# A change to a kernel

A Trainium2 kernel in raw Bass. Each change is traced through the code before it is run; then its result is given, and at the end why.

## The inputs

The reference program's inputs, by name, type and shape:

~~~text
x: float32 [1, 128, 512]
ctx_2048: float32 [1, 12544, 512]
L0_xattn_q_w: float32 [512, 512]
L0_xattn_q_b: float32 [512]
L0_xattn_k_w: float32 [512, 512]
L0_xattn_k_b: float32 [512]
L0_xattn_v_w: float32 [512, 512]
L0_xattn_v_b: float32 [512]
L0_xattn_k_img_w: float32 [512, 512]
L0_xattn_k_img_b: float32 [512]
L0_xattn_v_img_w: float32 [512, 512]
L0_xattn_v_img_b: float32 [512]
L0_xattn_o_w: float32 [512, 512]
L0_xattn_o_b: float32 [512]
L0_xattn_norm_q_w: float32 [512]
L0_xattn_norm_k_w: float32 [512]
L0_xattn_norm_k_img_w: float32 [512]
L0_attn_wq_codes: float32 [512, 2048]
L0_attn_wq_scales: float32 [16, 2048]
L0_attn_bq: float32 [2048]
L0_attn_wk_codes: float32 [512, 2048]
L0_attn_wk_scales: float32 [16, 2048]
L0_attn_bk: float32 [2048]
L0_attn_wv_codes: float32 [512, 2048]
L0_attn_wv_scales: float32 [16, 2048]
L0_attn_bv: float32 [2048]
L0_attn_wo_codes: float32 [2048, 512]
L0_attn_wo_scales: float32 [64, 512]
L0_attn_bo: float32 [512]
L0_ffn_gate_w: float32 [32, 512]
L0_ffn_gate_bias: float32 [32]
L0_ffn_w1: float32 [32, 512, 256]
L0_ffn_w2: float32 [32, 256, 512]
L0_ffn_w3: float32 [32, 512, 256]
L0_ffn_shared_gate: float32 [512, 512]
L0_ffn_shared_up: float32 [512, 512]
L0_ffn_shared_down: float32 [512, 512]
~~~

## The kernel

This version passes the check below. Parts that the changes do not touch are left out, as marked.

~~~python
import concourse.bass as bass
from concourse import mybir
from contextlib import ExitStack
F32 = mybir.dt.float32
F32R = mybir.dt.float32r
ALU = mybir.AluOpType
ACT = mybir.ActivationFunctionType
AX = mybir.AxisListType
P = 128
D = 512
DC = D // P
NH, HD = 16, 32
HC = P // HD
NK = 12544
IMG = 257
GK = 512
GT = GK // P
IT = 3
CD = DC // 2
NPOS = 7
TXT0 = IMG - 1
NG = 1 + (NK - TXT0) // GK
assert TXT0 + (NG - 1) * GK == NK and (IT - 1) * P < IMG <= IT * P
SH, SD = 16, 128
# ... lines 25 to 38 left out
def program(nc, t, out):
    ctx = ExitStack()
    with ctx:
# ... lines 42 to 46 left out
        def semaphore(name):
            return ctx.enter_context(nc.semaphore(name))
# ... lines 49 to 59 left out
        NST = 3
        stk = sb("k_stack", 64 * KB, [P, NH, GK], F32R)
        q_st = [sb(f"q_stack{i}", (96 + 8 * i) * KB, [P, NH, P], F32R) for i in range(2)]
# ... lines 63 to 82 left out
        PT_AT = (184, 186, 188, 174, 198, 200, 202, 204)
        NPT = len(PT_AT)
        pt_sb = [sb(f"pt{i}", at * KB, [P, GK]) for i, at in enumerate(PT_AT)]
        k_bias = [sb(f"k_bias{i}", at * KB, [P, D]) for i, at in enumerate((200, 190))]
        ot_sb = sb("ot_sb", 102 * KB, [P, D])
# ... lines 88 to 91 left out
        ident = sb("ident", 206 * KB, [P, P])
        small = sb("small", 206 * KB + 512, [P, 256])
        cols = iter(range(0, 256, 16))
        nm = [small[:, c:c + NH] for c in (next(cols), next(cols))]
        nm_init, ngm, dm, al = (small[:, c:c + NH] for c in (next(cols), next(cols), next(cols), next(cols)))
        ls = [small[:, c:c + NH] for c in (next(cols), next(cols))]
# ... lines 98 to 103 left out
        rl = small[:, 192:192 + NH]
# ... lines 105 to 109 left out
        TA = 3 * P
# ... lines 111 to 134 left out
        ynt_hi, ynt_lo = (sb(f"ynt_{n}", at * KB, [P, D], F32R) for n, at in (("hi", 200), ("lo", 202)))
# ... lines 136 to 150 left out
        x3t_hi, x3t_lo = (sb(f"x3t_{n}", at * KB, [P, D], F32R) for n, at in (("hi", 192), ("lo", 194)))
# ... lines 152 to 158 left out
        score, sc, gw = (rt[:, i, :] for i in range(3))
# ... lines 160 to 165 left out
        ps = [ctx.enter_context(nc.psum_tensor(f"ps{i}", [P, 512], F32)) for i in range(8)]
        ps_a, ps_t, ps_pt, ps_o = ps[0:2], ps[2], (ps[3], ps[7]), ps[4]
        ps_s = ps[5:7]
        NS = len(ps_s)
        ps_q = (*ps_pt, *ps_s)
# ... lines 171 to 178 left out
        e_dve = semaphore("dve_chain")
        e_lnx, e_lnxt, e_lnxc = semaphore("x_normed"), semaphore("x_normed_t"), semaphore("x_normed_t_stored")
        e_qp, e_qb, e_qsq = semaphore("q_projected"), semaphore("q_biased"), semaphore("q_squared")
        e_q3 = semaphore("q_repeated")
# ... lines 183 to 188 stand in the diff
        e_tt = semaphore("weight_sums")
        e_sum, e_ahi, e_ab = semaphore("key_sums"), semaphore("block_hi"), semaphore("block_split")
        e_pp, e_kpre = semaphore("product_done"), semaphore("first_product_biased")
        e_u2, e_p5 = semaphore("sum_copied"), semaphore("fifth_product_copied")
        e_chi, e_clo = semaphore("cx_hi"), semaphore("cx_lo")
        e_kp, e_vp = semaphore("k_projected"), semaphore("v_projected")
        e_kb, e_sq, e_r, e_kn = semaphore("k_biased"), semaphore("k_squared"), semaphore("k_rms"), semaphore("k_normed")
        e_kt, e_khi, e_klo, e_v = semaphore("k_transposed"), semaphore("kt_hi"), semaphore("kt_lo"), semaphore("v_stored")
        e_stk = [[semaphore(f"keys_stacked{i}_{j}") for j in range(HC)] for i in range(2)]
        e_qk = semaphore("scores")
        e_gm, e_nm, e_exp = semaphore("group_max"), semaphore("running_max"), semaphore("exp")
        e_pta = semaphore("pt_stored_by_scalar")
        e_pt, e_pte, e_pv = semaphore("p_transposed"), semaphore("pt_stored"), semaphore("pv_batch")
        e_dm, e_al, e_l1, e_l2 = semaphore("max_step"), semaphore("alpha"), semaphore("l_scaled"), semaphore("l_added")
        e_osc, e_oc, e_ot, e_oadd = semaphore("o_scaled"), semaphore("ot_stored"), semaphore("o_transposed"), semaphore("o_added")
# ... lines 204 to 219 left out
        e_ss, e_smax, e_sexp, e_sn = semaphore("self_scores"), semaphore("self_max"), semaphore("self_exp"), semaphore("self_normed")
# ... lines 221 to 246 left out
            return (loop or 1 <= s < NG), (loop or s + 1 < NG), (loop or 1 <= s <= NG), (loop or s >= 2)
        NPROD = NPOS * 3 * CD
        SLOTS = NH // 2
# ... lines 250 to 256 stand in the diff
        def score_bank(s, h):
            return (*ps_s, *ps_a)[h % 4] if draining(s, h) else ps_s[h % NS]
# ... lines 259 to 265 stand in the diff
            if not loop and s == 1:
                return 0, IMG
            if not loop and s == 2:
# ... lines 269 to 278 left out
        def _(eng):
            def load_weight(i):
                eng.dma_start(stage[i][:, :, :], wview(t[W_NAMES[i] + "_wt"])).then_inc(e_w[i], 16)
            def load(g, p):
                at = p * CD * P
                first = TXT0 + (g - 1) * GK + at if isinstance(g, int) else bass.ds(g * GK + (TXT0 - GK + at), CD * P)
                keys = slice(first, first + CD * P) if isinstance(g, int) else first
                eng.dma_start(cx[:, :, at:at + CD * P], cxt[:, :, keys]).then_inc(e_c[p], 16)
            def stack(p, image):
                keys = slice(0, IMG + 1 if image else GK)
                for j in range(HC):
                    for r, part in enumerate((kt_hi, kt_lo, kt_hi)):
                        eng.dma_start(stk[r * HD:(r + 1) * HD, p * NH // 2 + j:(p + 1) * NH // 2:HC, keys].bitcast(F32),
                                      part[j * HD:(j + 1) * HD, CD * p:CD * (p + 1), keys].bitcast(F32)).then_inc(e_stk[p][j], 16)
# ... lines 293 to 321 left out
            def step(eng, s, m, loop=False):
                cur, nxt, score, _ = parts(s, loop)
                if score:
# ... lines 325 to 327 left out
                    else:
                        eng.wait_ge(e_qk, (s - 1) * NH)
# ... lines 330 to 341 left out
                if 1 <= s < NG:
                    load_next(s)
                    eng.wait_ge(e_klo, s * GT + GT)
                    if score:
                        eng.wait_ge(e_qk, s * NH - NH // 2)
# ... lines 347 to 368 left out
            eng.wait_ge(e_pv, (NG - 1) * (NH // HC))
            load_matrix("k")
            eng.wait_ge(e_qk, NG * NH)
            load_matrix("v")
            eng.wait_ge(e_pv, NG * (NH // HC))
# ... lines 374 to 397 left out
        def _(eng):
            sel = row_ones[:, :, :]
            eng.memset(sel, 0.0).then_inc(e_pool, 1)
            eng.memset(ident[:, :], 0.0).then_inc(e_pool, 1)
# ... lines 402 to 477 left out
            def step(eng, s, m, loop=False):
                cur, nxt, _, _ = parts(s, loop)
# ... lines 480 to 503 left out
                def split_first(p):
                    free(p, 1)
                    tile1 = cx[:, :, 2 * p * P:(2 * p + 1) * P].rearrange("p (i c) k -> p i c k", i=2)
                    hi, lo = (blk[:, 0:2, part, :].rearrange("p i (c k) -> p i c k", c=CD) for part in range(2))
# ... lines 508 to 569 left out
                if s in (NG - 1, NG):
                    eng.wait_ge(e_al, s - 1)
                    eng.wait_ge(e_oadd, s - 2)
                    o3 = o_st[1][:, :].rearrange("p (h d) -> p h d", h=NH)
                    eng.tensor_tensor(o3, o3, al.unsqueeze(2).broadcast_to((P, NH, HD)), ALU.mult).then_inc(e_osc, 1)
# ... lines 575 to 591 left out
            eng.tensor_scalar(rstd_neg, rstd, -1.0, None, ALU.mult).then_inc(e_rs, 1)
        @block.scalar
        def _(eng):
            copy, exp, square = ACT.Copy, ACT.Exp, ACT.Square
# ... lines 596 to 632 left out
            def stack_queries(i, lo, hi):
                for c in range(lo, hi):
                    eng.wait_ge(e_qt, i * DC + c + 1)
                    eng.activation(q_st[i][0:NST * HD, c * HC:(c + 1) * HC, :],
                                   ps_q[c][0:NST * HD, :].rearrange("p (j q) -> p j q", j=HC), copy).then_inc(e_qst, 1)
            def square_keys(g, j, n):
                eng.wait_ge(e_kb, g * GT + j + 1)
                if g or j:
                    eng.wait_ge(e_sq, g * GT + j)
                eng.activation(squares[:, :], kb[KB_OF[j]][:, :], square, scale=D ** -0.5,
                               accum_out=k_ss[:, j:j + 1]).then_inc(e_sq, n)
            def scale_keys(g, j, n):
                eng.wait_ge(e_r, g * GT + j + 1)
                eng.activation(kb[KB_OF[j]][:, :], kb[KB_OF[j]][:, :], copy, scale=k_r[:, j:j + 1]).then_inc(e_kn, n)
            def keys_high(g, j, n):
                eng.wait_ge(e_kt, g * GT + j + 1)
                eng.activation(kt_hi[:, :, j * P:(j + 1) * P],
                               ps_t[:, :].rearrange("p (c k) -> p c k", c=DC), copy).then_inc(e_khi, n)
            def image():
# ... lines 652 to 660 left out
                eng.activation(q_sq[:, :], qf[:, :], square, scale=D ** -0.5, accum_out=q_ss).then_inc(e_qsq, 1)
# ... lines 662 to 664 left out
                scale_keys(0, *IMAGE_TILES[0])
                split_weight(2)
                square_keys(0, *IMAGE_TILES[1])
                keys_high(0, *IMAGE_TILES[0])
                square_keys(0, *IMAGE_TILES[2])
                scale_keys(0, *IMAGE_TILES[1])
                scale_keys(0, *IMAGE_TILES[2])
                keys_high(0, *IMAGE_TILES[1])
# ... lines 673 to 675 left out
                eng.activation(q_thrice[1][:, :, :].rearrange("p h (r d) -> p h r d", r=NST),
                               qf[:, :].rearrange("p (h d) -> p h d", h=NH).unsqueeze(2).broadcast_to((P, NH, NST, HD)),
                               copy).then_inc(e_q3, 1)
                keys_high(0, *IMAGE_TILES[2])
# ... lines 680 to 690 left out
            def step(eng, s, m, loop=False):
                cur, nxt, score, end = parts(s, loop)
                g = s - 1
                par = m % 2
                lo, hi = mask(s, loop)
                if not loop and s == 0:
                    image()
                    plain_values(0)
                    square_keys(1, 0, 1)
                    plain_values(1)
                    scale_keys(1, 0, 1)
                    split_weight(8)
# ... lines 703 to 714 stand in the diff
                    dst, done = ((u2_sb, e_u2), (p5_sb, e_p5))[i - 2]
                    eng.wait_ge(e_pp, s * (2 * NPOS) + (NPOS * p + i + 1))
                    if loop or s > 0:
# ... lines 718 to 731 stand in the diff
                def store_attention():
                    eng.wait_ge(e_pv, (s - 2) * (NH // HC) + NH // HC - (1 if s > NG else 0))
                    if s > 2:
                        eng.wait_ge(e_ot, s - 2)
                    if s <= NG:
                        eng.activation(ot_sb[:, :], ps_o[:, :], copy).then_inc(e_oc, 1)
                    else:
                        eng.activation(ot_sb[:, 0:TA], ps_o[:, 0:TA], copy).then_inc(e_oc, 1)
                        eng.wait_ge(e_pv, NG * (NH // HC))
                        eng.activation(ot_sb[:, TA:], ps_s[0][:, 0:P], copy).then_inc(e_oc, 1)
                def slot(j):
                    p, kk = j // (SLOTS // 2) - 1, j % (SLOTS // 2)
                    more = nxt if p == 0 else cur
                    if more and kk == 2:
                        store_product(p, 2)
                    if cur and j == 1:
                        square_keys(s, SQUARE_AT[j], 1)
# ... lines 749 to 755 stand in the diff
                        square_keys(s, SQUARE_AT[j], 1)
                    if cur and j in KT_AT:
                        if j == KT_AT[0]:
                            stacked_last()
                        keys_high(s, KT_AT.index(j), 1)
                    if score:
                        exponential(2 * j)
                    if more and kk == 2:
                        store_product(p, 3)
                    if score:
                        exponential(2 * j + 1)
                    if cur and j in SCALE_AT:
# ... lines 768 to 799 stand in the diff
                if i % NB == 0:
                    eng.wait_ge(e_wl[QKV[i // NB]], 16)
                if i == NWH - 1:
                    eng.wait_ge(e_ap, 1)
                elif i >= NWH:
# ... lines 805 to 808 left out
            eng.activation(xnt[:, 0:TA], ps_t[:, 0:TA], copy).then_inc(e_atc, 1)
            eng.wait_ge(e_at, 2)
            eng.activation(xnt[:, TA:], ps_s[0][:, 0:P], copy).then_inc(e_atc, 1)
# ... lines 812 to 814 left out
            eng.activation(ynt_hi[:, :], ps_t[:, :], copy).then_inc(e_lntc, 1)
# ... lines 816 to 828 left out
            for b in range(NB):
                eng.wait_ge(e_smax, b + 1)
                for i in range(HB):
                    h = b * HB + i
                    eng.activation(sp[:, h * P:(h + 1) * P], ps_sc[b][:, i * P:(i + 1) * P], exp,
                                               bias=s_nb[:, h:h + 1], scale=SD ** -0.5, accum_out=s_sum[:, h:h + 1]).then_inc(e_sexp, 1)
# ... lines 835 to 854 left out
            eng.activation(x3t[:, :], ps_t[:, :], copy).then_inc(e_lntc, 1)
            eng.activation(x3t_hi[:, :], ps_t[:, :], copy).then_inc(e_x3hi, 1)
            eng.wait_ge(e_lg, 1)
            eng.wait_ge(e_rs, 5)
            eng.activation(score, ps_lg[:, 0:NE], exp, scale=rstd_neg).then_inc(e_lge, 1)
# ... lines 860 to 870 left out
        def _(eng):
            n_dve = [0]
            def chain(ins):
                n_dve[0] += 1
                ins.then_inc(e_dve, 1)
                eng.wait_ge(e_dve, n_dve[0])
            n_centered = iter((2, 3))
            def center(dst, src):
# ... lines 879 to 881 left out
                eng.tensor_scalar(dst, src, mv[:, 0:1], None, ALU.subtract).then_inc(e_ln, 1)
            def split_weight(i):
# ... lines 884 to 891 left out
                eng.tensor_tensor(dst, whole, high.bitcast(F32), ALU.subtract).then_inc(e_wlo, 1)
# ... lines 893 to 897 left out
            eng.tensor_tensor(row_lo[:, :], row_sb[:, :], row_hi[:, :].bitcast(F32), ALU.subtract).then_inc(e_rowo, 1)
            eng.wait_ge(e_rs, 1)
            eng.tensor_scalar(ln_x[:, :], x_sb[:, :], mv[:, 0:1], rstd, ALU.subtract, ALU.mult).then_inc(e_lnx, 1)
# ... lines 901 to 903 left out
            def queries_low(i, lo, hi):
                low = slice((NST - 1) * HD, NST * HD)
                for c in range(lo, hi):
                    heads = q_st[i][low, c * HC:(c + 1) * HC, :]
                    eng.wait_ge(e_qst, i * DC + c + 1)
                    eng.tensor_tensor(heads, ps_q[c][low, :].rearrange("p (j q) -> p j q", j=HC), heads.bitcast(F32),
                                      ALU.subtract).then_inc(e_qlo, 1)
            def keys_low(g, j, n):
                part = slice(j * P, (j + 1) * P)
                eng.wait_ge(e_khi, g * GT + j + 1)
                eng.tensor_tensor(kt_lo[:, :, part], ps_t[:, :].rearrange("p (c k) -> p c k", c=DC),
                                  kt_hi[:, :, part].bitcast(F32), ALU.subtract).then_inc(e_klo, n)
            def image():
# ... lines 917 to 921 left out
                eng.tensor_tensor(qf[:, :], ps_s[0][:, :], q_rows[:, 0, :], ALU.add).then_inc(e_qb, 1)
# ... lines 923 to 929 left out
                eng.tensor_tensor(q_thrice[0][:, :, :].rearrange("p h (r d) -> p h r d", r=NST), by_stack(qn[:, :]),
                                  by_stack(q_rows[:, 2, :]), ALU.mult).then_inc(e_qh, 1)
# ... lines 932 to 936 left out
                eng.tensor_tensor(qf[:, :], qn[:, :], q_rows[:, 3, :], ALU.mult).then_inc(e_qh, 1)
# ... lines 938 to 954 left out
            def step(eng, s, m, loop=False):
                cur, nxt, score, end = parts(s, loop)
                g = s - 1
                par = m % 2
                lo, hi = mask(s, loop)
# ... lines 960 to 982 left out
                def values(p, k):
                    v = v_second[par][k] if p < 0 else v_first[(m + 1) % 3][k]
                    done(s, p, 4 if k else 5)
                    if k:
                        eng.wait_ge(e_p5, s * 2 + p)
                        if loop or s >= 2:
                            eng.wait_ge(e_pv, (s - 1) * (NH // HC))
# ... lines 990 to 1001 stand in the diff
                    old = nm_init if (not loop and s in (1, 2)) else nm[par]
                    eng.wait_ge(e_qk, g * NH + h + 1)
                    eng.tensor_reduce(ngm[:, h:h + 1], score_bank(s, h)[:, lo:hi], AX.X, ALU.max, negate=True).then_inc(e_gm, 1)
                    eng.wait_ge(e_gm, g * NH + h + 1)
                    eng.tensor_tensor(nm[1 - par][:, h:h + 1], ngm[:, h:h + 1], old[:, h:h + 1], ALU.min).then_inc(e_nm, 1)
                    if h == NH - 1:
                        eng.wait_ge(e_nm, g * NH + NH)
# ... lines 1009 to 1014 stand in the diff
                        eng.wait_ge(e_l2, (s - 2))
                        eng.wait_ge(e_oadd, (s - 2))
# ... lines 1017 to 1022 stand in the diff
                    if not loop and s == NG + 1:
                        eng.wait_ge(e_img, 3)
# ... lines 1025 to 1030 stand in the diff
                        eng.tensor_tensor(o3, o3, al.unsqueeze(2).broadcast_to((P, NH, HD)), ALU.mult).then_inc(e_osc, 1)
                def add_attention():
                    eng.wait_ge(e_ot, (s - 2) + 1)
                    eng.wait_ge(e_osc, (s - 2) + 1)
                    if not loop and s == NG + 1:
                        for i, (src, part) in enumerate(((ps_t[:, 0:TA], slice(0, TA)), (ps_s[1][:, 0:P], slice(TA, D)))):
                            n = (part.stop - part.start) // HD
                            heads = rl[:, part.start // HD:part.stop // HD].unsqueeze(2).broadcast_to((P, n, HD))
                            dst = o_st[0][:, part]
                            eng.wait_ge(e_ot, NG + i)
                            chain(eng.tensor_tensor(dst.rearrange("p (h d) -> p h d", h=n), src.rearrange("p (h d) -> p h d", h=n),
                                                    heads, ALU.mult))
                            eng.tensor_tensor(dst, dst, o_st[1][:, part], ALU.add).then_inc(e_osum, 1)
                    else:
                        eng.tensor_tensor(o_st[st][:, :], ps_t[:, :], o_st[st][:, :], ALU.add).then_inc(e_oadd, 1)
                def slot(j):
                    p, kk = j // (SLOTS // 2) - 1, j % (SLOTS // 2)
                    more = nxt if p == 0 else cur
                    if cur and j == 0 and s > 1:
                        second_key_tile(s - 1, 0)
                    if cur and j == 4:
                        second_key_tile(s, -1)
                    if s == 1 and j == 1:
                        eng.wait_ge(e_wlo, 9)
                    if more and kk == 1:
                        first_key_tile(p)
                    if more and kk == 3:
# ... lines 1058 to 1070 stand in the diff
                        first_key_tile_started(p)
                    if more and kk == 3:
# ... lines 1073 to 1106 stand in the diff
                eng.tensor_tensor(self_block(weight_lo, i), self_block(weight, i), weight_hi[i % NWH][:, :, :].bitcast(F32),
                                  ALU.subtract).then_inc(e_slo, 1)
            self_low(0)
            self_low(1)
# ... lines 1111 to 1115 left out
            def add_bias(n, b):
                part = qkv[n][:, b * 512:(b + 1) * 512]
                eng.wait_ge(e_bias[n], 16)
                eng.wait_ge(e_pj, NB * QKV.index(n) + b + 1)
                eng.wait_ge(e_rs, 3)
                eng.scalar_tensor_tensor(part, ps_pj[b % 2][:, :], rstd, part, ALU.mult, ALU.add).then_inc(e_pjb, 1)
            eng.wait_ge(e_lntc, 1)
            eng.tensor_tensor(ynt_lo[:, :], ps_t[:, :], ynt_hi[:, :].bitcast(F32), ALU.subtract).then_inc(e_ylo, 1)
# ... lines 1124 to 1128 left out
            chain(eng.tensor_tensor(x1[:, :], x1[:, :], bo_row[:, :], ALU.add))
            add_bias("v", 0)
            for b in range(NB):
# ... lines 1132 to 1134 left out
                chain(eng.tensor_reduce(s_max[:, hs], bank, AX.X, ALU.max))
                eng.tensor_scalar(s_nb[:, hs], s_max[:, hs], -SD ** -0.5, None, ALU.mult).then_inc(e_smax, 1)
            self_low(3 * NB - 1)
            for b in range(NB):
# ... lines 1139 to 1142 left out
                chain(eng.reciprocal(s_rec[:, hs], s_sum[:, hs]))
                part = sp[:, b * 512:(b + 1) * 512].rearrange("p (h k) -> p h k", h=HB)
                eng.tensor_tensor(part, part, s_rec[:, hs].unsqueeze(2).broadcast_to((P, HB, P)), ALU.mult).then_inc(e_sn, 1)
            def up_low(n):
                eng.wait_ge(e_13hi, n + 1)
                eng.tensor_tensor(w13_lo[n % 2][:, :, :], slot[n % NR][:, 0:DC, :], w13_hi[n % 2][:, :, :].bitcast(F32),
                                  ALU.subtract).then_inc(e_13lo, 1)
            def down_low(n):
                eng.wait_ge(e_2hi, n + 1)
                eng.tensor_tensor(w2_lo[n % 2][:, :, :], slot[n % NR][:, DC:, :], w2_hi[n % 2][:, :, :].bitcast(F32),
                                  ALU.subtract).then_inc(e_2lo, 1)
# ... lines 1154 to 1160 left out
            eng.tensor_tensor(x3t_lo[:, :], ps_t[:, :], x3t_hi[:, :].bitcast(F32), ALU.subtract).then_inc(e_x3lo, 1)
# ... lines 1162 to 1191 left out
            eng.tensor_scalar(gw, gw, wrec, RSCALE, ALU.mult, ALU.mult).then_inc(e_gw, 1)
            eng.wait_ge(e_gw, 1)
            for n in range(NX):
# ... lines 1195 to 1198 left out
                eng.scalar_tensor_tensor(m_h[n % 2][:, :], ps_h[n % 2][:, NF:2 * NF], g, m_a[n % 2][:, :],
                                         ALU.mult, ALU.mult).then_inc(e_hid, 1)
# ... lines 1201 to 1206 left out
                eng.tensor_tensor(m_lo[n % 2][:, :], ps_ht[n % 2][:, 0:NF], m_hi[n % 2][:, :].bitcast(F32),
                                  ALU.subtract).then_inc(e_mlo, 1)
# ... lines 1209 to 1211 left out
        def _(eng):
            def transposes(dst, src, n=DC):
                for c in range(n):
                    last = eng.transpose(dst[:, c * P:(c + 1) * P], src[:, c * P:(c + 1) * P], ident[:, :])
                return last
# ... lines 1217 to 1247 left out
            def image():
# ... lines 1249 to 1259 left out
                def transpose_keys(j):
                    eng.wait_ge(e_kn, j + 1)
                    if j:
                        eng.wait_ge(e_klo, j)
                    transposes(ps_t, kb[j]).then_inc(e_kt, IMAGE_TILES[j][1])
# ... lines 1265 to 1296 left out
            def step(eng, s, m, loop=False):
                cur, nxt, score, end = parts(s, loop)
                g = s - 1
                par = m % 2
                qi = 0 if (not loop and s == 1) else 1
# ... lines 1302 to 1304 left out
                def begin(p, i):
# ... lines 1306 to 1311 left out
                    elif i == 1:
                        eng.wait_ge(e_kb, before)
                    elif i == 2:
                        eng.wait_ge(e_kpre, s * 2 + p)
                    elif i == 3:
                        eng.wait_ge(e_kb, before + 1)
                    elif i == 4:
                        eng.wait_ge(e_u2, s * 2 + p)
                    elif i == 5:
# ... lines 1321 to 1323 left out
                def products_of_pair(p, kk):
                    for at in range(*PROD[kk:kk + 2]):
                        i, x = divmod(at, 3 * CD)
# ... lines 1327 to 1334 left out
                def transpose_keys(j):
                    eng.wait_ge(e_kn, s * GT + j + 1)
                    if j == 0 and (loop or s > 2):
                        eng.wait_ge(e_oadd, (s - 2))
# ... lines 1339 to 1346 stand in the diff
                        eng.wait_ge(e_kb if h == 10 else e_v, NG * GT)
                    elif draining(s, h) and (s, h) not in ((NG - 1, 8), (NG - 1, 9)):
                        eng.wait_ge(e_exp, g * NH + h + 1 - 4)
# ... lines 1350 to 1359 stand in the diff
                            go, ho = behind(gp, hp, 2)
                            dve = stored_by_dve(go, ho)
# ... lines 1362 to 1369 stand in the diff
                            eng.wait_ge(e_oc, gp)
                    c = hp // HC
                    back = s - gp
# ... lines 1373 to 1387 stand in the diff
                    eng.wait_ge(e_oc, (s - 2) + 1)
                    if cur:
                        eng.wait_ge(e_klo, s * GT + GT)
                    transposes(ps_t, ot_sb).then_inc(e_ot, 1)
                def slot(j):
                    p, kk = j // (SLOTS // 2) - 1, j % (SLOTS // 2)
# ... lines 1394 to 1400 stand in the diff
                        transpose_attention()
                    if score:
                        products_of_queries(2 * j)
                        products_of_queries(2 * j + 1)
                    if j in PV_AT and (score if j == PV_AT[1] else end):
                        for c in range(NH // HC // 2):
# ... lines 1407 to 1434 stand in the diff
            eng.wait_ge(e_osum, 2)
            eng.transpose(ps_s[0][:, 0:P], o_st[0][:, TA:], ident[:, :]).then_inc(e_at, 1)
            eng.wait_ge(e_wo, 16)
            for c in range(DC):
                eng.wait_ge(e_atc, 1 if c < TA // P else 2)
# ... lines 1440 to 1442 left out
            transposes(ps_t, yn).then_inc(e_lnt, 1)
            eng.wait_ge(e_lntc, 1)
            def project(n, b):
                i = QKV.index(n) * NB + b
# ... lines 1447 to 1460 left out
            def transpose_heads(n, b):
                i = QKV.index(n) * NB + b
# ... lines 1463 to 1477 left out
            def weigh_values(b):
                eng.wait_ge(e_sptc, b + 1)
                eng.wait_ge(e_pjb, 2 * NB + b + 1)
                for h in range(b * HB, (b + 1) * HB):
                    part = slice(h * P, (h + 1) * P)
                    last = eng.matmul(ps_sc[b][:, (h % HB) * P:(h % HB + 1) * P], sv[:, part], spt[:, part], start=True, stop=True)
                last.then_inc(e_so, 1)
# ... lines 1485 to 1512 left out
            transposes(ps_t, x3).then_inc(e_lnt, 1)
# ... lines 1514 to 1520 left out
            def expert_up(n):
# ... lines 1522 to 1524 left out
                hi, lo, h = w13_hi[n % 2], w13_lo[n % 2], ps_h[n % 2][:, :]
# ... lines 1526 to 1600 left out
~~~

## The check

Each version is built for the chip and then run in the instruction-level simulator with its race detector on. The run must end, and the outputs must be finite and agree with the reference within bounds. A version can fail by a data race, a semaphore race, a deadlock, NaN or inf, wrong values, a read of memory that it has not written, or a refusal by the build. The simulator fills memory that was never written with NaN and refuses most reads of bytes that still belong to an earlier tile.

## Change 1, to the kernel above

~~~diff
--- before.py
+++ after.py
@@ -183,6 +183,7 @@
         e_qh, e_qt, e_qst, e_qlo = semaphore("q_scaled"), semaphore("q_transposed"), semaphore("q_stacked"), semaphore("q_low_stacked")
         e_pz = semaphore("p_tails_zeroed")
         e_at, e_atc, e_ap = semaphore("attention_t"), semaphore("attention_t_stored"), semaphore("attention_projected")
+        e_dm2, e_al2 = semaphore("last_differences"), semaphore("last_scales")
         e_whi, e_wlo = semaphore("w_hi_split"), semaphore("w_lo_split")
         e_cx, e_cx0 = semaphore("image_loaded"), semaphore("first_tile_loaded")
         e_c = [semaphore(f"keys_loaded{i}") for i in range(2)]
@@ -250,7 +251,9 @@
         PROD = (0, 12, 18, 30, NPROD)
         PV_AT, KT_AT, OT_AT = (1, 5), (2, 3, 4, 5), 6
         SQUARE_AT, SCALE_AT = {0: 1, 1: 2, 4: 3}, {1: 1, 2: 2, 4: 3}
-        BY_DVE, BY_DVE_LAST = (0, 2, 8, 10), (0, 1, 7, 8, 10, 15)
+        BY_DVE = (0, 2, 8, 10)
+        BY_DVE_LAST = {NG - 2: (0, 2, 6, 8, 10, 12, 14), NG - 1: (0, 2, 4, 5, 6, 8, 10, 11, 12, 14)}
+        LAST_ORDER = (0, 4, 1, 5, 2, 6, 3, 7, 8, 9, 10, 11, 12, 13, 14, 15)
         LAG = 3
         def draining(s, h):
             return s >= NG or (s == NG - 1 and h >= NH // 2)
@@ -259,7 +262,9 @@
         def behind(g, h, lag):
             return (g, h - lag) if h >= lag else (g - 1, h - lag + NH)
         def stored_by_dve(g, h):
-            return h in (BY_DVE if g < NG - 2 else BY_DVE_LAST)
+            return h in BY_DVE_LAST.get(g, BY_DVE)
+        def head_at(g, x):
+            return LAST_ORDER[x] if g == NG - 1 else x
         def stored(dve, g, h):
             return sum(stored_by_dve(i, x) == dve for i in range(g + 1) for x in range(NH if i < g else h + 1))
         def mask(s, loop):
@@ -703,12 +708,11 @@
                     return
                 if not loop and s == 1:
                     eng.wait_ge(e_wlo, 8)
-                def store(h, lag):
-                    gp, hp = behind(g, h, lag)
+                def store(gp, hp):
                     if not stored_by_dve(gp, hp) and (score if gp == g else end):
                         eng.wait_ge(e_pt, gp * NH + hp + 1)
                         if gp > 0 or hp >= NPT:
-                            eng.wait_ge(e_pv, gp * (NH // HC) + (hp - NPT) // HC + 1)
+                            eng.wait_ge(e_pv, gp * (NH // HC) + (2 if gp == NG - 1 and hp >= NPT else (hp - NPT) // HC + 1))
                         n = P * (IT if gp == 0 else GT)
                         eng.activation(pt_sb[hp % NPT][:, 0:n], ps_pt[hp % 2][:, 0:n], copy).then_inc(e_pta, 1)
                 def store_product(p, i):
@@ -718,14 +722,19 @@
                         eng.wait_ge(e_v, s * GT + (2 * p + GT))
                     eng.activation(dst[:, :], ps_a[(p + i + 1) % 2][:, :], copy).then_inc(done, 1)
                 def exponential(h):
-                    eng.wait_ge(e_nm, g * NH + h + 1)
+                    col = head_at(g, h)
+                    if g == NG - 1:
+                        eng.wait_ge(e_gm, g * NH + h + 1)
+                    else:
+                        eng.wait_ge(e_nm, g * NH + h + 1)
                     if loop or g > 0 or h >= NP:
                         eng.wait_ge(e_pt, g * NH + h + 1 - NP)
                     pb = p_sb[h % NP]
                     if not loop and s == 2:
                         eng.activation(pb[:, 0:1], zero_col, copy).then_inc(e_mask, 1)
                     eng.activation(pb[:, lo:hi], score_bank(s, h)[:, lo:hi], exp,
-                                              bias=nm[1 - par][:, h:h + 1], accum_out=ls[1 - par][:, h:h + 1]).then_inc(e_exp, 1)
+                                   bias=(ngm if g == NG - 1 else nm[1 - par])[:, col:col + 1],
+                                   accum_out=ls[1 - par][:, col:col + 1]).then_inc(e_exp, 1)
                 def stacked_last():
                     for e in (*e_stk[0], *e_stk[1]):
                         eng.wait_ge(e, s * (16 * NST))
@@ -749,7 +758,7 @@
                     if nxt and j == 5:
                         square_keys(s + 1, 0, 1)
                     for h in (2 * j, 2 * j + 1):
-                        store(h, LAG)
+                        store(*behind(g, h, LAG))
                     if end and j == 2:
                         store_attention()
                     if cur and j in (0, 4):
@@ -768,32 +777,47 @@
                         scale_keys(s, SCALE_AT[j], 1)
                     if nxt and j == 6:
                         scale_keys(s + 1, 0, 1)
-                def drain(h):
-                    if cur and h == 8:
+                def drain_keys(j):
+                    if j == 4:
+                        square_keys(s, 3, 1)
                         keys_high(s, 2, 1)
-                        square_keys(s, 3, 1)
-                    if end and s >= NG and h == 7:
+                        store(g, 5)
+                    if j == 6:
+                        keys_high(s, 3, 1)
+                    exponential(2 * j)
+                    if j == 4:
+                        scale_keys(s, 3, 1)
+                    if j > 4:
+                        store(g, 2 * j - 3)
+                    exponential(2 * j + 1)
+                def drain(j):
+                    if j < 2:
+                        store(g - 1, 2 * j + 13)
+                    if j == 3:
                         store_attention()
-                    if score:
-                        exponential(h)
-                    if cur and h == 8:
-                        scale_keys(s, 3, 1)
-                    if cur and h in (8, 9):
-                        store(h, LAG)
-                    if cur and h == 10:
-                        keys_high(s, 3, 1)
-                    if s >= NG or h > 9:
-                        store(h, 2)
-                for j in range(SLOTS):
-                    if draining(s, 2 * j):
-                        drain(2 * j)
-                        drain(2 * j + 1)
+                    exponential(2 * j)
+                    if j >= 2:
+                        store(g, 2 * j - 4)
+                        store(g, 2 * j - 3)
+                    exponential(2 * j + 1)
+                if s == NG + 1:
+                    store(g - 1, 13)
+                    store(g - 1, 15)
+                    store_attention()
+                for j in range(SLOTS if s <= NG else 0):
+                    if s == NG:
+                        drain(j)
+                    elif draining(s, 2 * j):
+                        drain_keys(j)
                     else:
                         slot(j)
                 if score:
                     eng.wait_ge(e_dm, g + 1)
                     if loop or g > 0:
                         eng.wait_ge(e_osc, g)
+                    if s == NG:
+                        eng.wait_ge(e_dm2, 1)
+                        eng.activation(ls[par], ls[par], exp).then_inc(e_al2, 1)
                     eng.activation(al, dm, exp).then_inc(e_al, 1)
             steps(eng, step)
             def self_high(i):
@@ -990,12 +1014,11 @@
                     else:
                         eng.wait_ge(e_u2, s * 2 + p)
                     eng.tensor_tensor(v[:, :], bank(p, 4 if k else 5), (p5_sb if k else u2_sb)[:, :], ALU.add).then_inc(e_v, 1)
-                def store(h, lag):
-                    gp, hp = behind(g, h, lag)
+                def store(gp, hp):
                     if stored_by_dve(gp, hp) and (score if gp == g else end):
                         eng.wait_ge(e_pt, gp * NH + hp + 1)
                         if gp > 0 or hp >= NPT:
-                            eng.wait_ge(e_pv, gp * (NH // HC) + (hp - NPT) // HC + 1)
+                            eng.wait_ge(e_pv, gp * (NH // HC) + (2 if gp == NG - 1 and hp >= NPT else (hp - NPT) // HC + 1))
                         n = P * (IT if gp == 0 else GT)
                         eng.tensor_copy(pt_sb[hp % NPT][:, 0:n], ps_pt[hp % 2][:, 0:n]).then_inc(e_pte, 1)
                 def maximum(h):
@@ -1009,6 +1032,19 @@
                         if loop or s >= 2:
                             eng.wait_ge(e_al, g)
                         eng.tensor_tensor(dm, nm[1 - par], old, ALU.subtract).then_inc(e_dm, 1)
+                def last_maximum(x):
+                    h = head_at(g, x)
+                    eng.wait_ge(e_qk, g * NH + x + 1)
+                    eng.tensor_reduce(ngm[:, h:h + 1], score_bank(s, x)[:, lo:hi], AX.X, ALU.max, negate=True).then_inc(e_gm, 1)
+                def last_differences():
+                    new, old = nm[1 - par], nm[par]
+                    eng.wait_ge(e_gm, g * NH + NH)
+                    eng.tensor_tensor(new, ngm, old, ALU.min).then_inc(e_nm, 1)
+                    eng.wait_ge(e_nm, g * NH + 1)
+                    eng.wait_ge(e_al, g)
+                    eng.wait_ge(e_l2, s - 1)
+                    eng.tensor_tensor(ls[par], new, ngm, ALU.subtract).then_inc(e_dm2, 1)
+                    eng.tensor_tensor(dm, new, old, ALU.subtract).then_inc(e_dm, 1)
                 def scale_sums():
                     eng.wait_ge(e_al, (s - 2) + 1)
                     if loop or s > 2:
@@ -1017,6 +1053,9 @@
                     eng.tensor_tensor(l_st[st], l_st[st], al, ALU.mult).then_inc(e_l1, 1)
                     eng.wait_ge(e_exp, (s - 2) * NH + NH)
                     eng.wait_ge(e_l1, (s - 2) + 1)
+                    if s == NG + 1:
+                        eng.wait_ge(e_al2, 1)
+                        chain(eng.tensor_tensor(ls[par], ls[par], ls[1 - par], ALU.mult))
                     eng.tensor_tensor(l_st[st], l_st[st], ls[par], ALU.add).then_inc(e_l2, 1)
                 def scale_attention():
                     o3 = by_head(o_st[st])
@@ -1025,6 +1064,7 @@
                         eng.wait_ge(e_l2, NG)
                         chain(eng.reciprocal(rl, l_st[1]))
                         chain(eng.tensor_tensor(ngm, al, rl, ALU.mult))
+                        chain(eng.tensor_tensor(rl, ls[1 - par], rl, ALU.mult))
                         chain(eng.tensor_tensor(o3, o3, ngm.unsqueeze(2).broadcast_to((P, NH, HD)), ALU.mult))
                         eng.tensor_tensor(o_st[1][:, :], o_st[1][:, :], o_st[0][:, :], ALU.add).then_inc(e_osc, 1)
                     elif s < NG - 1:
@@ -1058,13 +1098,13 @@
                         values(p, 1)
                     for h in (2 * j, 2 * j + 1):
                         if j not in PV_AT:
-                            store(h, LAG)
+                            store(*behind(g, h, LAG))
                     if score:
                         maximum(2 * j)
                         maximum(2 * j + 1)
                     for h in (2 * j, 2 * j + 1):
                         if j in PV_AT:
-                            store(h, LAG)
+                            store(*behind(g, h, LAG))
                     if cur and j in KT_AT:
                         keys_low(s, KT_AT.index(j), 1)
                     if more and kk == 0:
@@ -1073,34 +1113,55 @@
                         values(p, 0)
                     if s == 1 and j == 0:
                         split_weight(8)
-                    if end and s < NG - 1 and j == 1:
+                    if end and j == 1:
                         scale_sums()
                     if end and s < NG - 1 and j == 2:
                         scale_attention()
                     if end and j == OT_AT:
                         add_attention()
-                def drain(h):
-                    if cur and h == 8:
+                def drain_keys(j):
+                    if j == 4:
                         second_key_tile(s, -1)
+                    maximum(2 * j)
+                    if j == 4:
                         keys_low(s, 2, 1)
-                    if score:
-                        maximum(h)
-                    if cur and h == 10:
+                    if j == 6:
                         keys_low(s, 3, 1)
-                    store(h, 4)
-                    if s == NG - 1 and h == 8:
+                    if j > 4:
+                        store(g, 2 * j - 4)
+                    maximum(2 * j + 1)
+                    if j == 5:
                         eng.reciprocal(rl, l_st[0]).then_inc(e_irl, 1)
-                    if end and h == 12:
+                    if j == 7:
+                        add_attention()
+                def drain(j):
+                    if j < 2:
+                        store(g - 1, 2 * j + 12)
+                    last_maximum(2 * j)
+                    if j >= 2:
+                        store(g, 2 * j - 4)
+                    last_maximum(2 * j + 1)
+                    if j >= 2:
+                        store(g, 2 * j - 3)
+                    if j == 2:
                         scale_sums()
-                        scale_attention()
-                    if end and h == 14:
+                    if j == 5:
                         add_attention()
-                for j in range(SLOTS):
-                    if draining(s, 2 * j):
-                        drain(2 * j)
-                        drain(2 * j + 1)
+                if s == NG + 1:
+                    store(g - 1, 14)
+                    scale_sums()
+                    scale_attention()
+                    add_attention()
+                for j in range(SLOTS if s <= NG else 0):
+                    if s == NG:
+                        drain(j)
+                    elif draining(s, 2 * j):
+                        drain_keys(j)
                     else:
                         slot(j)
+                if s == NG:
+                    store(g, 12)
+                    last_differences()
             steps(eng, step)
             def self_low(i):
                 eng.wait_ge(e_shi, i + 1)
@@ -1339,8 +1400,9 @@
                     eng.wait_ge(e_klo, s * GT + j)
                     transposes(ps_t, kb[KB_OF[j]]).then_inc(e_kt, 1)
                 def products_of_queries(h):
-                    if h % (NH // 2) < HC:
-                        eng.wait_ge(e_stk[h // (NH // 2)][h % HC], s * (16 * NST))
+                    head = head_at(g, h)
+                    if head % (NH // 2) < HC:
+                        eng.wait_ge(e_stk[head // (NH // 2)][head % HC], s * (16 * NST))
                     if not loop and s == 1 and h == 0:
                         eng.wait_ge(e_qlo, 2 * DC)
                     if s == NG - 1 and h in (10, 11):
@@ -1350,10 +1412,9 @@
                     elif loop or g > 0 or h >= NS:
                         eng.wait_ge(e_exp, g * NH + h + 1 - NS)
                     n = IMG + 1 if (not loop and g == 0) else GK
-                    eng.matmul(score_bank(s, h)[:, 0:n], q_st[qi][0:NST * HD, h, :], stk[0:NST * HD, h, 0:n],
+                    eng.matmul(score_bank(s, h)[:, 0:n], q_st[qi][0:NST * HD, head, :], stk[0:NST * HD, head, 0:n],
                                          start=True, stop=True).then_inc(e_qk, 1)
-                def transpose_probabilities(h, lag):
-                    gp, hp = behind(g, h, lag)
+                def transpose_probabilities(gp, hp):
                     if score if gp == g else end:
                         eng.wait_ge(e_exp, gp * NH + hp + 1)
                         if gp > 0 or hp >= 2:
@@ -1362,8 +1423,9 @@
                             eng.wait_ge(e_pte if dve else e_pta, stored(dve, go, ho))
                         transposes(ps_pt[hp % 2], p_sb[hp % NP], IT if gp == 0 else GT).then_inc(e_pt, 1)
                 def weigh_values(gp, hp):
+                    at = [head_at(gp, x) for x in range(NH)].index(hp)
                     for dve, e in ((True, e_pte), (False, e_pta)):
-                        eng.wait_ge(e, stored(dve, gp, hp))
+                        eng.wait_ge(e, stored(dve, gp, at))
                     if hp == HC - 1:
                         eng.wait_ge(e_v, gp * GT + GT)
                         if gp > 0:
@@ -1373,15 +1435,12 @@
                     vb = v_first[(m - back) % 3] + v_second[(m - back) % 2]
                     nk = IT if gp == 0 else GT
                     into = ps_s[0][:, 0:P] if s == NG + 1 and c == TA // P else ps_o[:, c * P:(c + 1) * P]
-                    if s == NG + 1 and c == TA // P:
-                        eng.wait_ge(e_oc, NG)
-                        transposes(ps_t, ot_sb, TA // P).then_inc(e_ot, 1)
                     for k in range(nk):
                         for jp in range(HC):
                             head = c * HC + jp
                             last = eng.matmul(into[jp * HD:(jp + 1) * HD, :],
                                               vb[k][:, head * HD:(head + 1) * HD],
-                                              pt_sb[head % NPT][:, k * P:(k + 1) * P],
+                                              pt_sb[[head_at(gp, x) for x in range(NH)].index(head) % NPT][:, k * P:(k + 1) * P],
                                               start=(k == 0), stop=(k == nk - 1))
                     last.then_inc(e_pv, 1)
                 def transpose_attention():
@@ -1394,7 +1453,7 @@
                     if s == 1 and j == 1:
                         eng.wait_ge(e_pz, 1)
                     for h in (2 * j, 2 * j + 1):
-                        transpose_probabilities(h, LAG)
+                        transpose_probabilities(*behind(g, h, LAG))
                     if cur and j in KT_AT:
                         transpose_keys(KT_AT.index(j))
                     if end and j == OT_AT:
@@ -1407,28 +1466,58 @@
                             weigh_values(*behind(g, 2 * j, 7 - HC * c))
                     if nxt if p == 0 else cur:
                         products_of_pair(p, kk)
-                def drain(h):
-                    if cur and h == 8:
+                def drain_keys(j):
+                    if j == 6:
+                        transpose_keys(3)
+                    products_of_queries(2 * j)
+                    products_of_queries(2 * j + 1)
+                    if j == 6:
+                        weigh_values(g, HC - 1)
+                        weigh_values(g, 2 * HC - 1)
+                    if j > 4:
+                        transpose_probabilities(g, 2 * j - 4)
+                    transpose_probabilities(g, 2 * j - 3)
+                    if j == 4:
                         transpose_keys(2)
-                    if score:
-                        products_of_queries(h)
-                    transpose_probabilities(h, LAG)
-                    if cur and h == 10:
-                        transpose_keys(3)
-                    gp, hp = behind(g, h, 6)
-                    if hp % HC == HC - 1 and (score if gp == g else end):
-                        weigh_values(gp, hp)
-                    if end and h == 12 and s <= NG:
+                    if j == 7:
                         transpose_attention()
-                    if end and h == 12 and s == NG + 1:
-                        eng.wait_ge(e_oc, NG + 1)
-                        eng.transpose(ps_s[1][:, 0:P], ot_sb[:, TA:], ident[:, :]).then_inc(e_ot, 1)
-                for j in range(SLOTS):
-                    if draining(s, 2 * j):
-                        drain(2 * j)
-                        drain(2 * j + 1)
+                def drain(j):
+                    if j < 2:
+                        transpose_probabilities(g - 1, 2 * j + 12)
+                        transpose_probabilities(g - 1, 2 * j + 13)
+                    if j == 2:
+                        weigh_values(g - 1, 3 * HC - 1)
+                        weigh_values(g - 1, 4 * HC - 1)
+                    products_of_queries(2 * j)
+                    products_of_queries(2 * j + 1)
+                    if j == 6:
+                        weigh_values(g, HC - 1)
+                        weigh_values(g, 2 * HC - 1)
+                    if j >= 2:
+                        transpose_probabilities(g, 2 * j - 4)
+                        transpose_probabilities(g, 2 * j - 3)
+                    if j == 4:
+                        transpose_attention()
+                def last_values():
+                    transpose_probabilities(g - 1, 12)
+                    transpose_probabilities(g - 1, 13)
+                    weigh_values(g - 1, 3 * HC - 1)
+                    transpose_probabilities(g - 1, 14)
+                    transpose_probabilities(g - 1, 15)
+                    weigh_values(g - 1, 4 * HC - 1)
+                    eng.wait_ge(e_oc, NG)
+                    transposes(ps_t, ot_sb, TA // P).then_inc(e_ot, 1)
+                    eng.wait_ge(e_oc, NG + 1)
+                    eng.transpose(ps_s[1][:, 0:P], ot_sb[:, TA:], ident[:, :]).then_inc(e_ot, 1)
+                for j in range(SLOTS if s <= NG else 0):
+                    if s == NG:
+                        drain(j)
+                    elif draining(s, 2 * j):
+                        drain_keys(j)
                     else:
                         slot(j)
+                if s == NG + 1:
+                    last_values()
             steps(eng, step)
             eng.wait_ge(e_osum, 1)
             transposes(ps_t, o_st[0], TA // P).then_inc(e_at, 1)
~~~

### Trace

1. Hunks in order.
- New semaphores `e_dm2`, `e_al2`.
- `BY_DVE_LAST` becomes a dict for groups NG-2, NG-1; `LAST_ORDER`, `head_at` permute the last group's heads.
- Scalar: `store(gp, hp)` with a new `e_pv` wait; `exponential` uses `ngm` and `e_gm` for g = NG-1; new `drain_keys`, `drain`, tail; `exp` of `ls[par]` on `e_dm2`.
- Vector: the same `store`; `last_maximum`, `last_differences` (`nm`, `ls`, `dm`); `scale_sums` and `scale_attention` gain products; `scale_sums` moves; new drains.
- Tensor: permuted `q_st`, `stk`, `pt_sb` indices; the `ps_t` transpose leaves `weigh_values` for `last_values`; new drains.

2. Constants: TXT0 = 256, NG = 1 + 12288/512 = 25, HC = 4, four `e_pv` per group, NPT = 8. Step 24 has g = 23, step 25 has g = 24, step 26 is the tail. NP is left out.

3. Is each transposed position stored once, in order? Group 23, Vector set (0,2,6,8,10,12,14). Slots 0-3 of step 24 cover positions 0-4. Vector `drain_keys` stores 6, 8, 10, `drain` stores 12, 14. Scalar stores 5, 7, 9, 11, then 13, 15. Group 24: Vector 0,2,4,5,6,8,10,11 at j = 2..7, then 12, then 14. Scalar 1,3,7,9, then 13, 15. Tensor transposes 5; 6,7; 8,9; 10,11; 12-15, and likewise group 24. The `stored` counts follow position order on each engine.

4. Deadlock in step 24? Tensor j=4: scores 8, 9, transpose 5, `transpose_keys(2)` waits `e_kn` >= 99, given by Scalar slot 2 (`SCALE_AT` {2: 2}). Scalar j=4 `keys_high(s, 2)` waits `e_kt` 99 before `exponential(8)`; Tensor reaches that transpose needing only exp 5 and store 3. Vector does `maximum(8)`, then `keys_low(2)`. At j=6 Tensor `transpose_keys(3)` needs `scale_keys(s, 3)` from Scalar j=4; `weigh_values(23, 7)` needs Vector store 6 (j=5) and Scalar store 7 (j=5). Stores 8 and 9 wait `e_pv` 92+1 = 93, given by `weigh_values(23, 3)` at j=6, before transposes 10, 11 need them. At j=7 `transpose_attention` waits `e_oc` 23 (slot 2) and `e_klo` 100 (Vector j=6). No cycle appears.

5. Deadlock in step 25? Vector `store(23, 12)` waits `e_pv` 94, made at step 24 j=6. Tensor j=2 weighs (23, 11), (23, 15), giving 95 and 96; store (24, 0) waits 96-2+1 = 95, stores 4-7 wait 96. Stores 8 and up wait 98, given at j=6 by `weigh_values(24, 3)` and `(24, 7)`, with `at` = 6 and 7; these need Vector store 6 and Scalar store 7, both j=5, ahead of the 98 waits. Scalar `store_attention` at j=3 waits 96 and `e_ot` 23; Tensor j=4 waits `e_oc` 24; Vector j=5 waits `e_ot` 24 and `e_osc` 24, which the Pool block at s = 25 gives after `e_al` 24. Transposes (24,4), (24,5) precede `transpose_attention`, and Scalar's j=3 needs nothing from j=4. Positions 0-7 hold heads 0-7, so a wait of 98 frees all eight `pt_sb` before reuse.

6. Tail, step 26. Tensor `last_values`: transpose 12 waits store 10, 13 waits store 11; `weigh_values(24, 11)` gives `e_pv` 99. Transpose 14 waits Vector `store(g, 12)` at the end of step 25, 15 waits Scalar store 13. `weigh_values(24, 15)` waits Vector store 14 and Scalar store 15, giving 100. Scalar runs store 13, store 15, then `store_attention`: wait 99, copy `ps_o[:, 0:TA]` (`e_oc` 25), wait 100, copy `ps_s[0]` (26). Tensor writes `ps_s[0]` meanwhile, not `ps_o`. Its last score (position 12) was read by exp 12, which transpose 12 waited on. `ps_t` is rewritten after `e_oc` 25; Vector's j=5 `add_attention` read it. Vector store 14 follows that read with waits on other engines only.

7. The `ps_t` question from step 6: is the read complete before the rewrite? The Trainium skill, PSUM page, calls the Vector queue strict FIFO, yet its VectorE page warns that order alone is no fence. `last_differences` waits on Vector's own `e_gm` 400 after that `add_attention`, before store 14, whose increment Tensor waits on; `scale_sums` and the tail reuse the same chain. The rewrite follows a later completed Vector instruction.

8. `e_nm` counts: groups 0-23 give 384; `last_differences` waits g·NH+1 = 385, met by its own `min`. `e_al` 24 orders the `dm` write; `e_dm` reaches 25.

9. Is `ngm` or `nm` written while Scalar reads it? In step 24 `nm[1]` is new and Scalar's exps use it as bias; in step 25 (par = 1, taking m = s, set in lines left out) new is `nm[0]`, last read by exps of group 22, ordered through `e_qk`. `ngm` column `col` is written once, and `exponential` waits `e_gm` position+1. In step 26 `ngm` is overwritten after the `e_exp` 400 wait in `scale_sums`.

10. `ls[par]` in `last_differences`, step 25: Scalar exps accumulate into `ls[1 - par]` = `ls[0]`; `ls[1]` held group 23 sums, read by `scale_sums` at j=2, closed by `eng.wait_ge(e_l2, s - 1)` = 24. `ls[0]` was read by `scale_sums` in step 24 slot 1 (group 22); exps of step 25 wait `e_gm`, later on Vector, after Vector's own `e_nm` waits. Scalar's in-place exp waits `e_dm2`.

11. The moved `scale_sums`: at step 24, j=1, it waits `e_al` 23 and `e_exp` 368, both from step 23. It reads `al`; Scalar rewrites `al` at the end of step 24 after `e_dm` 24, from `maximum(15)`, later on Vector with own-engine waits between. At step 25 the read at j=2 precedes `e_dm` 25, and `e_l2` 24 is waited explicitly. Its wait on `e_oadd` 23 is met by step 24 j=7.

12. Values in step 26, par = 0: `ls[0]` holds sums against the group maximum, `ls[1]` = exp(new - ngm) with exponent <= 0. l = l·al + sums·factor; `ngm = al·rl` scales the old output, `rl = ls[1]·rl` scales the last PSUM result. Columns are indexed by head through `col`, and `pt_sb` by position. The `chain` calls close the read-after-write pairs; `e_al2` orders the factor.

13. `score_bank` in step 24: h = 8, 9 wait `e_exp` h+1-NS for `ps_s`; h = 10, 11 use `ps_a` after `e_kb`/`e_v` 100. Vector reduce and Scalar exp on one bank stay ordered by `e_nm` (in step 25 by `e_gm`). `reciprocal(rl, l_st[0])` moves to j=5; the reader of `e_irl` is in lines left out. `stk` waits follow `head`: positions 0,2,4,6 give heads 0-3, positions 8-11 heads 8-11, and head 4 at position 1 has 4 % 8 >= HC, so no wait. Head 4 lies in `stk[..., j:8:4]` with j = 0, covered by `e_stk[0][0]` at position 0. Head 5 comes at position 3 after head 1 at position 2, heads 6, 7 likewise.

14. Weighing: no count, order or value fault follows from the printed lines. The riskiest new access is the reuse of `ls[par]`, closed by `eng.wait_ge(e_l2, s - 1)` and `e_al2`; next is the `ps_t` rewrite of step 7, which rests on a transitive order. The forecast is a pass, with a data race as the remaining possibility.

Verdict before the run: it passes the check (chance of passing: 66 in 100).

### Result

The version passed the check. It also gave the right result on a Trainium2 chip.

## Why change 1 passed

A near version failed with a data race:

~~~text
RaceCondition: Single-core race (core 0)
WRITE(pt6_111) without proper synchronization with prior op READ(pt6_111) which is PE instruction #6112, but this WRITE is only synchronized with PE instructions through #6102.
Prior Instruction I-20095 :  PE Matmult out=[dt.float32@ps4_set+49152:[[512, 32], [1, 128]]] in=[dt.float32@pt6_111_set:[[512, 128], [1, 128]], dt.float32@v_first0_0_67_set+96:[[512, 128], [1, 32]]] start_tensor_calc=True stop_tensor_calc=False tile_size=(128, 32) tile_position=(0, 96) 
Current Instruction I-10817 : DVE TensorCopy wait:S[pv_batch]>=96 out=[dt.float32@pt6_111_set:[[512, 128], [1, 512]]] in=[dt.float32@ps3_set:[[512, 128], [1, 512]]]  update:S[pt_stored]++1
~~~

From that version to this one:

~~~diff
--- before.py
+++ after.py
@@ -713,5 +713,5 @@
                         eng.wait_ge(e_pt, gp * NH + hp + 1)
                         if gp > 0 or hp >= NPT:
-                            eng.wait_ge(e_pv, gp * (NH // HC) + (hp - NPT) // HC + 1)
+                            eng.wait_ge(e_pv, gp * (NH // HC) + (2 if gp == NG - 1 and hp >= NPT else (hp - NPT) // HC + 1))
                         n = P * (IT if gp == 0 else GT)
                         eng.activation(pt_sb[hp % NPT][:, 0:n], ps_pt[hp % 2][:, 0:n], copy).then_inc(e_pta, 1)
@@ -817,4 +817,5 @@
                         eng.wait_ge(e_osc, g)
                     if s == NG:
+                        eng.wait_ge(e_dm2, 1)
                         eng.activation(ls[par], ls[par], exp).then_inc(e_al2, 1)
                     eng.activation(al, dm, exp).then_inc(e_al, 1)
@@ -1018,5 +1019,5 @@
                         eng.wait_ge(e_pt, gp * NH + hp + 1)
                         if gp > 0 or hp >= NPT:
-                            eng.wait_ge(e_pv, gp * (NH // HC) + (hp - NPT) // HC + 1)
+                            eng.wait_ge(e_pv, gp * (NH // HC) + (2 if gp == NG - 1 and hp >= NPT else (hp - NPT) // HC + 1))
                         n = P * (IT if gp == 0 else GT)
                         eng.tensor_copy(pt_sb[hp % NPT][:, 0:n], ps_pt[hp % 2][:, 0:n]).then_inc(e_pte, 1)
@@ -1423,6 +1424,7 @@
                         transposes(ps_pt[hp % 2], p_sb[hp % NP], IT if gp == 0 else GT).then_inc(e_pt, 1)
                 def weigh_values(gp, hp):
+                    at = [head_at(gp, x) for x in range(NH)].index(hp)
                     for dve, e in ((True, e_pte), (False, e_pta)):
-                        eng.wait_ge(e, stored(dve, gp, hp))
+                        eng.wait_ge(e, stored(dve, gp, at))
                     if hp == HC - 1:
                         eng.wait_ge(e_v, gp * GT + GT)
~~~

The permutation `LAST_ORDER` is the weak place: in group 24, `pt_sb` is filled by position while `weigh_values` reads by head. Head 3 sits at position 6, so `weigh_values(g, HC - 1)` in step 25 reads `pt_sb[6]`. `at = [...].index(hp)` with `eng.wait_ge(e, stored(dve, gp, at))` makes Tensor wait for the stores through position 6.

The near version waited on `stored(dve, gp, hp)`, positions 0-3 only. That sufficed in the original kernel, where head equals position. The message fits: I-20095 reads `pt6` with `v_first0_0` at +96, head 3, a pairing only group 24 has. I-10817 copies `ps3` into `pt6` after `pv_batch>=96`, which is 96 + (6-8)//4 + 1, Vector's store of position 6 (position 14 of that group waits 98, and group 23's stores into `pt6` wait 92 and 94). The matmul ran before its data was stored, so the message reports the store as an unordered write after a read.

The rule comes from the Trainium skill, "Trainium Architecture — The Big Picture": engines run in parallel and only semaphores order them.

The changed `e_pv` wait in Vector's `store` leaves position 6 at 96. It covers a second reuse (not run): position 11 overwrites `pt_sb[3]`, head 5, read by batch 98, where the old formula gave 97, though the store's `e_pt` wait already covers that batch, since Tensor transposes position 11 after `weigh_values(24, 7)`. The new wait is 98.

The trace in hindsight. Step 5 decided it: it computed `at` = 6 and 7 and the wait of 98 for positions 8 and up. Step 14 ranked `ls[par]` riskiest and left out this `pt_sb` access.

Step 4 is false in "needing only exp 5 and store 3": scores 8 and 9 first wait `e_exp` 375 and 376 (exps 6, 7), and `transpose_keys(2)` waits `e_klo` 98. No cycle follows. Step 6 is false in "with waits on other engines only": between that read and store 14, `last_differences` waits on Vector's own `e_gm`, `e_nm` and `e_l2`, which step 7 then uses.

Step 9 guessed m = s; `v_first0` in the message agrees modulo 3. Step 13 rested on the left-out reader of `e_irl`, step 2 on NP. The race detector reported no race on the `ps_t` rewrite of step 7; the chip run gave right values.

To carry over. When a change permutes the order in which heads are produced, convert every semaphore count between head and position: the reader must wait for the largest position it reads, and a store into a reused buffer must wait for the batch that reads the head held there.
